# A change to a kernel

A Trainium2 kernel in raw Bass. Each change is traced through the code before it is run; then its result is given, and at the end why.

## The inputs

The reference program's inputs, by name, type and shape:

~~~text
L0_attn_x: float32 [4, 1024, 128]
L0_attn_Wq: float32 [128, 128]
L0_attn_Wk: float32 [128, 128]
L0_attn_Wv: float32 [128, 128]
L0_attn_Wo: float32 [128, 128]
L0_attn_W_down_kv: float32 [128, 32]
L0_attn_W_up_k: float32 [32, 128]
L0_attn_W_up_v: float32 [32, 128]
L0_ffn_w_router: float32 [128, 8]
L0_ffn_fc1_w: float32 [8, 128, 256]
L0_ffn_fc2_w: float32 [8, 128, 128]
L0_ffn_gate_w: float32 [128, 256]
L0_ffn_up_w: float32 [128, 256]
L0_ffn_down_w: float32 [256, 128]
~~~

## The kernel

This version passes the check below. Parts that the changes do not touch are left out, as marked.

~~~python
from contextlib import ExitStack
import numpy as np
import concourse.bass as bass
from concourse import mybir
F32 = mybir.dt.float32
F32R = mybir.dt.float32r
BF16 = mybir.dt.bfloat16
I32 = mybir.dt.int32
U32 = mybir.dt.uint32
ALU = mybir.AluOpType
ACT = mybir.ActivationFunctionType
AX_X = mybir.AxisListType.X
P = 128
HEADS = 16
HD = 8
CLAMP = 10000.0
DECAY_RATE = 0.01 * 0.01
EPS = 1e-5
SCORE_LIMIT = 40.0
SUM_LIMIT = 1e16
NPART = 2
GROUPS = [(0, 3, 0, 32), (3, 6, 32, 64), (6, 7, 64, 80)]
GROUP = GROUPS[-1][1]
BLOCKS = GROUPS[-1][3]
def shape_constants(S, D):
    pos = np.arange(S, dtype=np.float64) - S // 2
    rows = np.stack([np.exp(-DECAY_RATE * pos), np.exp(DECAY_RATE * pos)]).astype(np.float32)
    j, i = np.arange(P)[:, None].astype(np.float64), np.arange(P)[None, :].astype(np.float64)
    diag = np.exp(-2 * DECAY_RATE * np.maximum(j - i, 0.0))
    head_sum = np.zeros((P, 32))
    head_sum[np.arange(D), np.arange(D) // HD] = 1.0
    lane = np.tile(np.arange(8, dtype=np.float64), (P, 4))
    product = np.arange(P) // HD % (NPART * NPART)
    sign = -np.stack([product // NPART, product % NPART], axis=1)
    rows_of = [np.tril(np.ones((8, 8)), -1), np.tril(np.ones((GROUP, GROUP)), -1), P * np.arange(GROUP * 4), np.arange(BLOCKS)]
    pack = np.concatenate([np.eye(P), diag, head_sum, lane, np.triu(np.ones((P, P)), 1), np.ones((P, P))]
                          + [np.tile(r.reshape(1, -1), (P, 1)) for r in rows_of] + [sign], axis=1).astype(np.float32)
    c = np.arange(2 * S - P, dtype=np.float64)[None, :]
    band = np.exp(-DECAY_RATE * np.abs(c - j - (S - P))).astype(np.float32)
    return rows, pack, band
def block_kernel(nc, x, Wq, Wk, Wv, Wo, Wd, Wuk, Wuv, Wr, fc1, fc2, gate_w, up_w, down_w,
                 decay_rows, const_pack, decay_band, out):
    B, S, D = x.shape
    L = Wd.shape[1]
    E, _, F2 = fc1.shape
    F = F2 // 2
    NT = S // P
    HALF = S // 2
    CT = HALF // P
    NCH = B * 2
    QUADS = HEADS // 4
    NQ = NCH * QUADS
    TPC = QUADS * NT
    TILES = NCH * TPC
    NE = E + gate_w.shape[1] // F
    UB = 4
    UNITS = BLOCKS // UB
    HROWS = NPART * NPART * HD
    SCALE = float(np.float32(1.0) / (np.sqrt(np.float32(D)) + np.float32(1e-8)))
    NORM_LIMIT = (SCORE_LIMIT / SCALE) ** 2
    assert D == P and HEADS * HD == P and F == P and S == 1024 and NE == E + 2 and 4 * HROWS == P and E == 8
    for c0, c1, b0, b1 in GROUPS:
        assert (b1 - b0) * P >= 2 * HALF * (c1 - c0) + (E - 1) * (P - 1) and b0 % UB == b1 % UB == 0
    x_half = x.rearrange("b (h t p) d -> (b h) p t d", h=2, p=P)
    out_half = out.rearrange("b (h t p) d -> (b h) p t d", h=2, p=P)
    stack_dram = nc.dram_tensor("stack_dram", (2, NCH, HEADS * HROWS, 2 * HALF), F32, kind="Internal").ap()
    sorted_dram = nc.dram_tensor("sorted_dram", (BLOCKS * P, D), F32, kind="Internal").ap()
    result_dram = nc.dram_tensor("result_dram", (BLOCKS * P, D), F32, kind="Internal").ap()
    expert_dram = nc.dram_tensor("expert_dram", (E, P, 3 * F), F32, kind="Internal").ap()
    raw_dram = nc.dram_tensor("raw_dram", (2, P, S), F32, kind="Internal").ap()
    with ExitStack() as ctx:
        def sb(name, shape, dt=F32):
            return ctx.enter_context(nc.sbuf_tensor(name, shape, dt))
        def sem(name):
            return ctx.enter_context(nc.semaphore(name))
# ... lines 76 to 78 left out
        V = sb("V", [P, 2, NT, HEADS // 2, 3 * (HD + 1)])
# ... lines 80 to 120 left out
        before = cpk[:, 2 * P + 64:3 * P + 64]
# ... lines 122 to 124 left out
        def const_row(n):
            at[0] += n
            return cpk[:, at[0] - n:at[0]]
# ... lines 128 to 132 left out
        AHEAD = 4
# ... lines 134 to 145 left out
        YD, GD = len(y_blk), len(gathered)
# ... lines 147 to 158 left out
        ps = ctx.enter_context(nc.psum_tensor("ps", [P, 8, HALF], F32))
        bank = [ps[:, n, :] for n in range(8)]
        SLOTS, OUT_BANK, SIDE_BANK, BANKS = 3, 6, 7, 8
# ... lines 162 to 179 left out
        scores_ready, diag_done, exp_done, pv_done, o_evacuated = (sem(n) for n in (
            "scores_ready", "diag_done", "exp_done", "pv_done", "o_evacuated"))
        side_ready, side_kept = sem("side_ready"), sem("side_kept")
        chosen_ready, slots_ready = sem("chosen_ready"), sem("slots_ready")
        ring_ready, ring_by_dve, ring_by_act = sem("ring_ready"), sem("ring_by_dve"), sem("ring_by_act")
# ... lines 185 to 201 left out
        def crossing(c, kt):
            return kt // CT == c % 2
        crossings = [0]
        for n in range(2 * TILES):
            c, kt = n // 2 // TPC, n // 2 % NT
            crossings.append(crossings[-1] + crossing(c, kt))
        def side_places(c):
# ... lines 209 to 220 left out
            if c == 0:
                places.update({("v", 1): (1,), ("operand", 0): (2,), ("operand", 1): (3,), ("operand", 2): (4,), ("operand", 3): (5,),
                               ("operand", 4): (6,), ("k", 1): (7,), ("q", 1): (9,), ("xT", p): (11, 12), ("norm", 0): (13,), ("q", p): (14,),
                               ("k", p): (15, 16), ("v", p): (17, 18), ("norm", 1): (23,)})
            if c == NCH - 2:
                places["flag", 0] = (14,)
            gone = [n for n in places if n[0] in ("xT", "q", "k", "v", "norm") and p >= NCH and n[1] > 1
                    or n[0] in ("a", "wo", "x", "lg", "cnt") and d < 0 or n[0] == "cnt" and d >= GROUP or n[0] == "o" and n[1] < 0]
            for n in gone:
                del places[n]
            return dict(sorted(places.items(), key=lambda item: item[1]))
        def side_names(c):
            return list(side_places(c))
        numbers = {}
        for c in range(NCH):
            for name in side_names(c):
                numbers[name] = len(numbers) + 1
        SIDE_TOTAL = len(numbers)
        LAST = NCH - 1
        def piece(kind, *numbers):
            return [(kind,) + (n if isinstance(n, tuple) else (n,)) for n in numbers]
        work = piece("shared", 0) + piece("unit", *range(10)) + piece("shared", 1) + piece("unit", 10, 11) + piece("shared", 2)
        work += piece("unit", 12, 13) + piece("shared", 3) + piece("unit", 14, 15, 16) + piece("shared", 4) + piece("unit", 17, 18, 19)
        work += piece("shared", 5, 6) + piece("dense", *((LAST, e) for e in range(E))) + piece("shared", LAST)
        assert len(work) == UNITS + NCH + E * (NCH - GROUP) and [w[1] for w in work if w[0] == "unit"] == list(range(UNITS))
        FIRST_UNITS = GROUPS[0][3] // UB
        LAST_STEPS = {0: "o", 1: "a", 2: "wo", 6: "x", 8: "lg"}
        FINISH_AT = {0: (14, 15, 16), 1: (17, 18, 19), 2: (20, 21, 22), 3: (25, 26, 27), 4: (28, 29, 30), 5: (31, 32, 33), 6: (35, 36, 36), LAST: (36, 36, 36)}
        FINISH_ORDER = list(FINISH_AT)
        ROWS_AT = [22, 23, 31, 32, 35, 36, 36, 36]
        ring = {}
        def ring_names(k):
            names = []
            if k + 1 < len(work) and work[k + 1][0] == "unit":
                names += [("T",) + work[k + 1]]
            if k < len(work):
                w = work[k]
                for i in range(2 if w[0] == "shared" else 1):
                    names += [("p",) + w + (i,), ("g",) + w + (i,)]
            if k:
                names += [("dn",) + work[k - 1]]
            if k in LAST_STEPS:
                names += [("last", LAST_STEPS[k])]
            return names
        by_engine = {"dve": 0, "act": 0}
        for k in range(len(work) + 1):
            for name in ring_names(k):
                eng = "act" if name[0] in ("T", "p") or name[:2] == ("dn", "unit") else "dve"
                by_engine[eng] += 1
                ring[name] = (len(ring) + 1, eng, by_engine[eng])
        ring_order = list(ring)
        def fetch_after(c, i):
            n = [ring["dn", "unit", b1 // UB - 1][0] + (2 * CT * (c - c0) + i) * 3 // 2 for c0, c1, b0, b1 in GROUPS if c0 <= c < c1][0]
            k = FINISH_AT[c][0]
            return min(n, (ring[("g",) + work[k] + (0,)] if k < len(work) else ring[("dn",) + work[k - 1]])[0])
        def ring_bank(name):
            return bank[ring[name][0] % BANKS]
        pairs = [name[1:] for name in ring_order if name[0] == "p"]
        pair_no = {w: i for i, w in enumerate(pairs)}
        def pair_user(i):
            return ("dn",) + pairs[i][:-1]
        at = [0]
        def unit_weights(u):
            return w_first[u].rearrange("p (k n) -> p k n", k=UB) if u in w_first else wblk[u % AHEAD]
        def unit_rows(u):
            return x_first.get(u, x_blk[u % AHEAD])
        def small_tile(n, *dims):
            at[0] += n
            v = small[:, at[0] - n:at[0]]
            return v.rearrange("p (c k) -> p c k", c=CT) if dims else v
# ... lines 291 to 296 left out
        top_i = small_tile(CT * 8, 1).bitcast(U32)
        weights = [small_tile(CT * 8, 1) for _ in range(NCH - GROUP)]
        stats2 = [small_tile(CT * 6, 1) for _ in range(2)]
        w1, w2 = ([small_tile(CT) for _ in range(NCH)] for _ in range(2))
# ... lines 301 to 305 left out
        def quad(Q):
            return (0, 2, 1, 3)[Q % QUADS]
        OPERANDS = [(0, 0, 0), (1, 0, 0), (1, 0, 1), (0, 0, 1), (1, 1, 1)]
        OPERAND_BANKS = [7, 3, 2, 5, 4]
        def operand(Q, i):
            n, h, v = OPERANDS[i]
            return keys[:, Q, h, v, :] if n else queries[:, Q, v, :]
        def operand_weights(Q, i):
            return wide_w[:, Q, OPERANDS[i][0], :]
        def quad_columns(Q, w):
            return w[:, quad(Q) * 4 * HD:(quad(Q) + 1) * 4 * HD].rearrange("p (h d) -> p h d", h=4).unsqueeze(2).to_broadcast([P, 4, NPART * NPART, HD])
        def wide(Q, n):
            return wide_w[:, Q, n, :].rearrange("p (h i d) -> p h i d", h=4, i=NPART * NPART)
        def operand_x(i):
            n, h, v = OPERANDS[i]
            return x_scaled[2 * h + (v ^ n)]
        def stack_rows(n, p, i):
            return stack_dram[n, p].rearrange("(h i d) s -> i h d s", h=HEADS, i=NPART * NPART)[i]
        def stage_part(n, p, i):
            a = i // NPART if n == 0 else i % NPART
            return stage[:, p % 2, n, a, :, :].rearrange("r v s -> r (v s)").bitcast(F32)
        def tok(t):
            return slice(t * P, (t + 1) * P)
        def by_tile(v):
            return v.rearrange("p (t d) -> p t d", t=CT)
        PARTS = NPART * NPART * 16
        @block.sync
        def _(sp):
            def load_x(p):
                sp.dma_start(by_tile(x_tok[:, p % 2, :]), x_half[p]).then_inc(x_loaded[p % 2], 16)
            def load_res(d):
                if d >= 2:
                    sp.wait_ge(side_kept, numbers["wo", d - 2])
                sp.dma_start(by_tile(x_res[:, d % 2, :]), x_half[d]).then_inc(res_loaded[d % 2], 16)
            def load_quad(Q):
                c, g, u = Q // QUADS, quad(Q), Q % 2
                rows = slice(g * P, (g + 1) * P)
                near, far, v = c % 2, 1 - c % 2, 1 - c % 2
                sp.dma_start(keys[:, u, near, :, :].rearrange("r v s -> r (v s)").bitcast(F32),
                             stack_dram[1, c, rows, :]).then_inc(stack_loaded[u], 16)
                sp.dma_start(keys[:, u, far, v, :].bitcast(F32),
                             stack_dram[1, c // 2 * 2 + far, rows, v * HALF:(v + 1) * HALF]).then_inc(stack_loaded[u], 16)
                sp.dma_start(queries[:, u, :, :].rearrange("r v s -> r (v s)").bitcast(F32),
                             stack_dram[0, c, rows, :]).then_inc(stack_loaded[u], 16)
            def store_parts(n, p, s, cols=slice(0, 2 * HALF)):
                for i in range(NPART * NPART):
                    sp.dma_start(stack_rows(n, p, i)[:, :, cols], stage_part(n, p, i)[:, cols]).then_inc(s, 16)
# ... lines 353 to 368 left out
            def load_registers(n):
                for j in range(len(block_reg), min(len(block_reg) + n, BLOCKS)):
                    block_reg.append(sp.value_load(block_e[0:1, j:j + 1], min_val=0, max_val=E - 1))
            def load_rows(u):
                sp.dma_start(unit_rows(u).rearrange("p (k d) -> p k d", k=UB),
                             sorted_dram[u * HALF:(u + 1) * HALF, :].rearrange("(k p) d -> p k d", p=P)).then_inc(unit_rows_loaded[u % AHEAD], 16)
            def load_weights(u):
                if u >= AHEAD:
                    sp.wait_ge(ring_ready, ring["dn", "unit", u - AHEAD][0])
                for k in range(UB):
                    sp.dma_start(unit_weights(u)[:, k, :], expert_dram[bass.ds(block_reg[u * UB + k], 1), :, :].rearrange("o p n -> (o p) n")).then_inc(blocks_loaded[u % AHEAD], 16)
            block_reg = []
            for Q in range(NQ):
# ... lines 382 to 394 left out
                if Q == 1:
# ... lines 396 to 402 left out
                    sp.dma_start(sorted_dram.rearrange("(u p r) d -> p u (r d)", p=P, r=UB),
                                 y_pre[:, :].unsqueeze(1).to_broadcast([P, UNITS, HALF])).then_inc(rows_cleared, 16)
                if g == 0:
                    load_res(c)
# ... lines 407 to 412 left out
                if c == NCH - 1:
                    sp.wait_ge(slots_ready, 2)
                    load_registers(8)
                if g == 3 and c == NCH - 3:
# ... lines 417 to 422 left out
                    sp.dma_start(dn_sb[:, E:NE, :], down_w.rearrange("(j i) h -> i j h", j=2)).then_inc(s_experts, 16)
            sp.wait_ge(rows_sent[0], 2 * GROUPS[0][1] * CT * 16)
            sp.wait_ge(split_by_pool, 2 * NCH - 4)
            load_rows(0)
            load_rows(1)
            sp.wait_ge(experts_joined, 32)
            load_weights(0)
            sp.wait_ge(side_kept, numbers["v", LAST])
            load_rows(2)
            load_rows(3)
            load_weights(1)
            sp.wait_ge(scores_ready, 2 * TILES)
            load_weights(2)
            sp.wait_ge(pv_done, TILES)
            load_weights(3)
            sp.wait_ge(slots_ready, 2 * len(GROUPS))
            for u in range(UNITS):
                if u + AHEAD < UNITS:
# ... lines 441 to 474 left out
        def _(pool):
            links = [0]
            def link(ins):
                links[0] += 1
                ins.then_inc(pool_chain, 1)
                pool.wait_ge(pool_chain, links[0])
            def rest(ins):
                links[0] += 1
                ins.then_inc(pool_chain, 1)
            def split(n, p, v):
                h = p % 2
                src, tab = qk[:, h, n, :], rows_sb[:, v ^ n, h * HALF:(h + 1) * HALF]
                hi, lo = (stage[:, h, n, a, v, :] for a in range(NPART))
                rest(nc.gpsimd.tensor_tensor(hi, src, tab, ALU.mult))
                link(nc.gpsimd.tensor_tensor(pool_f[:, v, :], src, tab, ALU.mult))
                rest(nc.gpsimd.tensor_tensor(lo, pool_f[:, v, :], hi.bitcast(F32), ALU.subtract))
            def split_end():
                pool.wait_ge(pool_chain, links[0])
                pool.sem_inc(split_by_pool, 1)
            def square(n, p):
                src = qk[:, p % 2, n, :]
                return nc.gpsimd.tensor_tensor(squares[:, n, :], src, src, ALU.mult)
            def squares_of(p):
                if p:
                    pool.wait_ge(side_kept, numbers["norm", p - 1])
                rest(square(0, p))
                square(1, p).then_inc(squared, 1)
            def ln1_rows(d):
                pool.wait_ge(var_ready, d + 1)
                link(nc.gpsimd.tensor_tensor(rstd, var, mhalf, ALU.pow))
                rows = by_tile(xn[:, d, :])
                link(nc.gpsimd.tensor_tensor(rows, by_tile(y_pre[:, :]), mv[:, :, 0:1].to_broadcast([P, CT, P]), ALU.subtract))
                nc.gpsimd.tensor_tensor(rows, rows, rstd.unsqueeze(2).to_broadcast([P, CT, P]), ALU.mult).then_inc(xn_ready, 1)
            def ln2_powers(i, n):
                pool.wait_ge(var2_ready, i + n)
                cols = slice(CT * i, CT * (i + n))
                means = mv2_all.rearrange("p (c k) -> p c k", k=2)[:, cols, 0]
                link(nc.gpsimd.tensor_tensor(rstd2_all[:, cols], var2_all[:, cols], mhalf_wide[:, 0:CT * n], ALU.pow))
                nc.gpsimd.tensor_tensor(shift2_all[:, cols], means, rstd2_all[:, cols], ALU.mult).then_inc(rstd2_ready, n)
            def gap_power(d):
                pool.wait_ge(gap_ready, d + 1)
                nc.gpsimd.tensor_tensor(gexp, ebase, gap, ALU.pow).then_inc(gexp_ready, 1)
            def send(k, begun, n):
                for s in range(2):
                    if n > 0:
                        pool.wait_ge(begun, n + 2 * s)
                    pool.indirect_dma_start(out=sorted_dram, out_offset=bass.IndirectOffsetOnAxis(ap=slots[:, s, k:k + 1], axis=0),
                                            in_=xn[:, k // CT, tok(k % CT)], in_offset=None,
                                            bounds_check=BLOCKS * P - 1, oob_is_err=False).then_inc(rows_sent[[k < c1 * CT for c0, c1, b0, b1 in GROUPS].index(True)], 16)
            def fetch(c):
                rows = [b1 * P for c0, c1, b0, b1 in GROUPS if c0 <= c < c1][0]
                if c >= GD:
                    pool.wait_ge(combined, c - GD + 1)
                for t in range(CT):
                    for s in range(2):
                        pool.wait_ge(ring_ready, fetch_after(c, 2 * t + s))
                        pool.indirect_dma_start(out=gathered[c % GD][:, s, tok(t)], out_offset=None, in_=result_dram[0:rows, :],
                                                in_offset=bass.IndirectOffsetOnAxis(ap=slots[:, s, c * CT + t:c * CT + t + 1], axis=0),
                                                bounds_check=rows - 1, oob_is_err=False).then_inc(results_gathered[c % GD], 16)
            nc.gpsimd.memset(mhalf_wide, -0.5).then_inc(consts_done, 1)
            nc.gpsimd.memset(ebase, float(np.e)).then_inc(consts_done, 1)
            def first_parts(n, p, triangles):
                for v in triangles:
                    split(n, p, v)
                pool.wait_ge(pool_chain, links[0])
                pool.sem_inc(first_split, 1)
            pool.wait_ge(s_wq, 16)
            for Q in range(2):
                nc.gpsimd.tensor_copy(wide(Q, 0), quad_columns(Q, Wq_sb)).then_inc(weights_wide, 1)
            pool.wait_ge(fold_copied, 3)
            nc.gpsimd.tensor_copy(wide(1, 1), quad_columns(1, wfold[:, 2, :])).then_inc(weights_wide, 1)
            pool.wait_ge(s_rows, 32)
            pool.wait_ge(first_kept, 3)
            first_parts(1, 0, (0, 1))
            pool.wait_ge(first_kept, 4)
            first_parts(0, 0, (0, 1))
            pool.wait_ge(side_kept, numbers["k", 1])
            first_parts(1, 1, (1,))
            squares_of(0)
            first_parts(1, 1, (0,))
            pool.wait_ge(side_kept, numbers["q", 1])
            first_parts(0, 1, (0, 1))
            squares_of(1)
            pool.wait_ge(consts_done, 3)
            for c in range(NCH):
                d, p = c - 1, c + 2
                if c == NCH - 1:
                    pool.wait_ge(slots_ready, 3)
                    for k in range(12, 15):
                        send(k, exp_done, 2 * (TPC * c + 4 + 2 * (k - 12)))
                if c == NCH - 2:
                    for k in range(2, 10):
                        send(k, exp_done, 2 * (TPC * c + 2 * k - 3))
                if p < NCH:
                    pool.wait_ge(side_kept, numbers["q", p])
                    if p < 4:
                        pool.wait_ge(first_stored, 3 * PARTS)
                    if p == 3:
                        pool.wait_ge(second_stored, 2 * PARTS)
                    elif p >= 4:
                        pool.wait_ge(parts_stored[p % 2], (p // 2 - 1) * 2 * PARTS)
                    split(0, p, 0)
                    split(0, p, 1)
                    split_end()
                    pool.wait_ge(side_kept, numbers["k", p])
                    squares_of(p)
                if d >= 0:
                    ln1_rows(d)
                if c == NCH - 2:
                    for k in range(10, 12):
                        send(k, exp_done, 2 * (TPC * c + 2 * k - 1))
                if c == NCH - 1:
                    for k in range(15, 19):
                        send(k, exp_done, 2 * (TPC * c + 12 + 2 * (k - 15)))
                if p < NCH:
                    split(1, p, 0)
                    split(1, p, 1)
                    split_end()
                if d >= 0:
                    gap_power(d)
                if c == NCH - 1:
                    for k in range(19, 24):
                        send(k, exp_done, 2 * (TPC * c + 21 + 2 * (k - 19)))
                if c == NCH - 3:
                    pool.wait_ge(rows_cleared, 16)
                    pool.wait_ge(slots_ready, 1)
                    for k in range(2):
                        send(k, exp_done, 2 * (TPC * c + 28 + 2 * k))
            pool.wait_ge(slots_ready, 5)
            for k in range(24, 28):
                send(k, exp_done, 2 * (TILES - 1) if k == 24 else 0)
            ln1_rows(LAST)
            gap_power(LAST)
            def units_stored(n):
                for buf in range(YD):
                    pool.wait_ge(results_stored[buf], 16 * len(range(buf, n, YD)))
            for c in range(GROUP):
                for c0, c1, b0, b1 in GROUPS:
                    if c == c0:
                        units_stored(b1 // UB)
                fetch(c)
                if c in (2, 5, 6):
                    ln2_powers({2: 0, 5: 2, 6: 4}[c], 2)
            pool.wait_ge(side_kept, numbers["flag", 0])
            fits = pool.value_load(flag[0:1, 0:1], min_val=0, max_val=P)
            ln2_powers(NCH - 2, 2)
            with pool.If(fits < P):
                pool.wait_ge(fast_over, 1)
                for d in range(NCH):
                    pool.wait_ge(gf_dve, 28 * d + 2)
                    nc.gpsimd.tensor_tensor(rstd, var, mhalf, ALU.pow).then_inc(gf_pool, 1)
                    pool.wait_ge(gf_dve, 28 * d + 5)
                    nc.gpsimd.tensor_tensor(gexp, ebase, gap, ALU.pow).then_inc(gf_pool, 1)
                    pool.wait_ge(gf_dve, 28 * d + 27)
                    nc.gpsimd.tensor_tensor(rstd2[0], var2[0], mhalf, ALU.pow).then_inc(gf_pool, 1)
        @block.scalar
        def _(act):
            act.dma_start(Wkv_sb[:, 0, :], Wk).then_inc(s_wkv, 16)
            act.dma_start(Wkv_sb[:, 1, :], Wv).then_inc(s_wkv, 16)
            act.dma_start(Wd_sb[:, :], Wd).then_inc(s_wkv, 16)
            act.dma_start(Wu_sb[:, 0, :], Wuk).then_inc(s_wkv, 16)
            act.dma_start(Wu_sb[:, 1, :], Wuv).then_inc(s_wkv, 16)
            act.dma_start(Wq_sb[:, :], Wq).then_inc(s_wq, 16)
            def keep_fold(k, dst, src):
                act.wait_ge(fold_done, k)
                nc.scalar.activation(dst, src, ACT.Copy).then_inc(fold_copied, 1)
            def keep_xT(h):
                act.wait_ge(first_turned, h + 1)
                nc.scalar.activation(xT[:, h, :], bank[h], ACT.Copy).then_inc(first_kept, 1)
            def round_operand(i):
                act.wait_ge(first_made, i + 1)
                nc.scalar.activation(operand(0, i), bank[OPERAND_BANKS[i]], ACT.Copy).then_inc(first_rounded, 1)
            def keep_first(k, n):
                act.wait_ge(first_ready, k)
                nc.scalar.activation(qk[:, 0, n, :], bank[k - 1], ACT.Copy).then_inc(first_kept, 1)
# ... lines 650 to 663 left out
            def exponential(n):
                m, j, s = n // 2, n % 2, n % SLOTS
                if m >= 3 and j == 0:
                    act.wait_ge(pv_done, m - 2)
                if crossing(m // TPC, m % NT):
                    act.wait_ge(diag_done, crossings[n + 1])
                else:
                    act.wait_ge(scores_ready, n + 1)
                nc.scalar.activation(probs[:, m % 3, 2 * j:2 * j + 2, :], ps[:, 2 * s:2 * s + 2, :], ACT.Exp, scale=SCALE).then_inc(exp_done, 1)
            for n in range(2 * TILES):
                exponential(n)
            def rows_out(i):
                c = FINISH_ORDER[i]
                act.wait_ge(rstd2_ready, i + 1)
                for t in range(CT):
                    last = nc.scalar.activation(acc[c][:, tok(t)], acc[c][:, tok(t)], ACT.Identity, bias=shift2[c][:, t:t + 1], scale=rstd2[c][:, t:t + 1])
                last.then_inc(out_ready, 1)
            def load_rows(u):
                for n, (c0, c1, b0, b1) in enumerate(GROUPS):
                    if n and u * UB == b0:
                        act.wait_ge(rows_sent[n], 2 * (c1 - c0) * CT * 16)
                act.dma_start(unit_rows(u).rearrange("p (k d) -> p k d", k=UB),
                              sorted_dram[u * HALF:(u + 1) * HALF, :].rearrange("(k p) d -> p k d", p=P)).then_inc(unit_rows_loaded[u % AHEAD], 16)
            def store_results(u):
                act.wait_ge(ring_by_act, ring["dn", "unit", u][2])
                act.dma_start(result_dram[u * HALF:(u + 1) * HALF, :].rearrange("(k p) d -> p k d", p=P),
                              y_blk[u % YD].rearrange("p (k d) -> p k d", k=UB)).then_inc(results_stored[u % YD], 16)
            act.wait_ge(pv_done, TILES)
            rows_done, unstored = 0, None
            for name in ring_order:
                while ring[name][0] > ring[("dn",) + work[ROWS_AT[rows_done] - 1]][0]:
                    rows_out(rows_done)
                    rows_done += 1
                number, eng, count = ring[name]
                if eng != "act":
                    continue
                act.wait_ge(ring_ready, number)
                if name[0] == "T":
                    nc.scalar.activation(xT_blk[:, name[2] % 2, :], ring_bank(name), ACT.Copy).then_inc(ring_by_act, 1)
                    u = name[2] + AHEAD
                    if u < UNITS:
                        load_rows(u)
                elif name[0] == "p":
                    i = pair_no[name[1:]]
                    if i >= 3:
                        act.wait_ge(ring_by_dve, ring[("g",) + pairs[i - 3]][2])
                    nc.scalar.activation(silu[:, i % 3, :], ring_bank(name), ACT.Silu).then_inc(ring_by_act, 1)
                else:
                    u = name[2]
                    if u >= YD:
                        act.wait_ge(results_stored[u % YD], 16 * (u // YD))
                    nc.scalar.activation(y_blk[u % YD], ring_bank(name), ACT.Copy).then_inc(ring_by_act, 1)
                if unstored is not None:
                    store_results(unstored)
                unstored = name[2] if name[:2] == ("dn", "unit") else None
            for i in range(rows_done, NCH):
                rows_out(i)
            act.wait_ge(side_kept, numbers["flag", 0])
            fits = act.value_load(flag[0:1, 0:1], min_val=0, max_val=P)
            with act.If(fits < P):
                act.wait_ge(fast_over, 1)
                for b in range(B):
                    with act.Fori(0, HEADS * NT) as n:
                        act.wait_ge(g_chain, n * 9 + (b * HEADS * NT * 9 + 7))
                        nc.scalar.activation(g_probs, g_scores, ACT.Exp, bias=g_stat[:, 0:1],
                                             accum_out=g_stat[:, 1:2]).then_inc(g_act, 1)
                    for d in (2 * b, 2 * b + 1):
                        for e in range(NE):
                            act.wait_ge(gf_pe, 24 * d + 5 + 2 * e)
                            nc.scalar.activation(silu[:, 0, :], bank[0], ACT.Silu).then_inc(gf_act, 1)
        @block.tensor
        def _(pe):
            mm = nc.tensor.matmul
            def turn(dst, src, tiles=range(CT)):
                for t in tiles:
                    last = nc.tensor.transpose(dst[:, tok(t)], src[:, tok(t)], ident)
                return last
            def first_operand(i):
                mm(bank[OPERAND_BANKS[i]], operand_weights(0, i), operand_x(i), start=True, stop=True).then_inc(first_made, 1)
# ... lines 743 to 773 left out
            def scores(n):
# ... lines 775 to 783 left out
                if n >= SLOTS:
                    pe.wait_ge(exp_done, n - SLOTS + 1)
                cut = min(max(kt * P - c % 2 * HALF, 0), HALF)
                for v, lo, hi in ((1, 0, cut), (0, cut, HALF)):
# ... lines 788 to 794 left out
            def outputs(m):
# ... lines 796 to 801 left out
                if kt == 0 and half == 0 and Q:
                    pe.wait_ge(o_evacuated, Q // 2)
                pe.wait_ge(exp_done, 2 * m + 2)
                for i in range(4):
                    last = mm(bank[OUT_BANK][32 * i:32 * i + 2 * (HD + 1), :],
# ... lines 807 to 810 left out
            def side(name):
                count[0] += 1
                assert numbers[name] == count[0], name
                if count[0] > 1:
                    pe.wait_ge(side_kept, count[0] - 1)
                return bank[SIDE_BANK]
            def out_project(dst, tiles=range(CT)):
                for t in tiles:
                    last = mm(dst[:, tok(t)], aT[:, tok(t)], Wo_sb[:, :], start=True, stop=True)
                return last
            def route(dst, d, tiles=range(CT)):
                for t in tiles:
                    last = mm(dst[:, t * E:(t + 1) * E], xnT[:, d, tok(t)], Wr_sb[:, :], start=True, stop=True)
                return last
# ... lines 825 to 884 left out
            def place(name):
# ... lines 886 to 888 left out
                if ring_count[0] <= BANKS:
# ... lines 890 to 893 left out
                    else:
                        pe.wait_ge(exp_done, 2 * TILES)
                else:
                    number, eng, k = ring[ring_order[ring_count[0] - 1 - BANKS]]
                    pe.wait_ge(ring_by_act if eng == "act" else ring_by_dve, k)
                return bank[n]
            def turn_block(u):
                dst = place(("T", "unit", u))
                pe.wait_ge(unit_rows_loaded[u % AHEAD], 16 * (u // AHEAD + 1))
                turn(dst, unit_rows(u)).then_inc(ring_ready, 1)
            def up(w, i, k):
                dst = place(("pg"[k],) + w + (i,))
                if w[0] == "unit":
                    u = w[1]
                    pe.wait_ge(ring_by_act, ring["T", "unit", u][2])
                    pe.wait_ge(blocks_loaded[u % AHEAD], UB * 16 * (u // AHEAD + 1))
                    for b in range(UB):
                        last = mm(dst[:, tok(b)], unit_weights(u)[:, b, k * F:(k + 1) * F], xT_blk[:, u % 2, tok(b)], start=True, stop=True)
                else:
# ... lines 913 to 915 left out
                    last = mm(dst, up_sb[:, e, k * F:(k + 1) * F], xnT[:, c, :], start=True, stop=True)
                last.then_inc(ring_ready, 1)
            def down(w):
                dst = place(("dn",) + w)
                hids = [hid[:, i % 4, :] for i, pair in enumerate(pairs) if pair[:-1] == w]
                pe.wait_ge(ring_by_dve, ring[("g",) + w + (len(hids) - 1,)][2])
                for t in range(CT):
# ... lines 923 to 926 left out
                    else:
                        mm(dst[:, tok(t)], hids[0][:, tok(t)], dn_sb[:, E, :], start=True, stop=False)
                        last = mm(dst[:, tok(t)], hids[1][:, tok(t)], dn_sb[:, E + 1, :], start=False, stop=True)
                last.then_inc(ring_ready, 1)
            def last_step(k):
                what = LAST_STEPS[k]
# ... lines 933 to 945 left out
                else:
                    pe.wait_ge(ring_by_dve, ring["last", "x"][2])
                    last = route(dst, LAST)
                last.then_inc(ring_ready, 1)
            pe.wait_ge(s_experts, 5 * 16)
            for k in range(len(work) + 1):
# ... lines 952 to 1021 left out
        def _(dve):
# ... lines 1023 to 1025 left out
            def rest(ins):
                links[0] += 1
                ins.then_inc(dve_chain, 1)
            def link(ins):
                rest(ins)
                dve.wait_ge(dve_chain, links[0])
            def keep_values(p, src):
                for half in range(2):
                    rest(copy(V[:, p // 2 % 2, CT * (p % 2):CT * (p % 2 + 1), :, 2 * half * (HD + 1):2 * half * (HD + 1) + HD],
                              src.rearrange("r (t w k d) -> r w t k d", t=CT, w=2, k=HEADS // 2)[:, half]))
                return nc.vector.bn_stats(vstat[:, p, :], src)
# ... lines 1037 to 1048 left out
            def scale_x(h, k):
                dve.wait_ge(first_kept, h + 1)
                tt(x_scaled[2 * h + k], xT[:, h, :], rows_sb[:, k, h * HALF:(h + 1) * HALF], ALU.mult).then_inc(scaled, 1)
            def second_parts(dst, src, i):
                return stt(dst, dst.bitcast(F32), sign[:, OPERANDS[i][0]:OPERANDS[i][0] + 1], src, ALU.mult, ALU.add)
            def first_operand(i):
                dve.wait_ge(first_rounded, i + 1)
                second_parts(operand(0, i), bank[OPERAND_BANKS[i]], i).then_inc(first_operands, 1)
# ... lines 1057 to 1062 left out
            def taken(name):
                count[0] += 1
                assert numbers[name] == count[0], name
                dve.wait_ge(side_ready, count[0])
                return bank[SIDE_BANK]
            def keep(name, dst):
                copy(dst, taken(name)).then_inc(side_kept, 1)
# ... lines 1070 to 1082 left out
            def aggregate(st, m, v, s, negated=None):
                for t in range(CT):
                    last = nc.vector.bn_aggr(m[:, t, :], st[:, t, :])
                link(last)
                if negated is not None:
                    link(ts(negated, negated, -1.0, None, ALU.mult))
                ts(v, m[:, :, 1], EPS, None, ALU.add).then_inc(s, 1)
            def statistics(src, st, m, v, s, negated=None):
                for t in range(CT):
                    last = nc.vector.bn_stats(st[:, t, :], src[:, tok(t)])
                link(last)
                aggregate(st, m, v, s, negated)
            def normal_rows(dst, src, m, r):
                for t in range(CT):
                    last = ts(dst[:, tok(t)], src[:, tok(t)], m[:, t, 0:1], r[:, t:t + 1], ALU.subtract, ALU.mult)
                return last
            def add_residual(src, d):
                dve.wait_ge(res_loaded[d % 2], 16 * (d // 2 + 1))
                if d:
                    dve.wait_ge(xn_ready, d)
                return tt(y_pre[:, :], src, x_res[:, d % 2, :], ALU.add)
            def keep_logits(b):
                return copy(logits, b[:, 0:CT * E].rearrange("t (c e) -> t c e", c=CT))
            def route_first():
                for t in range(CT):
                    last = nc.vector.max(top8[:, t, :], logits[:, t, :])
                link(last)
                return tt(gap, top8[:, :, 1], top8[:, :, 0], ALU.subtract)
            def route_lanes(d):
                for t in range(CT):
                    last = nc.vector.max_index(top_i[:, t, :], top8[:, t, :], logits[:, t, :])
                link(last)
                link(copy(idx_f, top_i))
                lanes = lane8.rearrange("t (c e) -> t c e", c=CT)
                for s in range(2):
                    rest(tt(onehot[:, s, d, :, :], lanes, idx_f[:, :, s:s + 1].to_broadcast([P, CT, E]), ALU.is_equal))
                dve.wait_ge(dve_chain, links[0])
            def route_weights(d):
                link(ts(w2[d], gexp, 1.0, None, ALU.add))
                link(nc.vector.reciprocal(w1[d], w2[d]))
                link(tt(w2[d], gexp, w1[d], ALU.mult))
            def route_dense(d, wts):
                rest(tt(eq1, onehot[:, 0, d, :, :], w1[d].unsqueeze(2).to_broadcast([P, CT, E]), ALU.mult))
                link(tt(eq2, onehot[:, 1, d, :, :], w2[d].unsqueeze(2).to_broadcast([P, CT, E]), ALU.mult))
                return tt(wts, eq1, eq2, ALU.add)
            def choose(d):
                link(tt(running[:, 1:CT + 1, :], onehot[:, 0, d, :, :], onehot[:, 1, d, :, :], ALU.add))
                for t in range(2, CT):
                    link(tt(running[:, t, :], running[:, t, :], running[:, t - 1, :], ALU.add))
                tt(running[:, CT, :], running[:, CT, :], running[:, CT - 1, :], ALU.add).then_inc(chosen_ready, 1)
# ... lines 1133 to 1135 left out
            def order_counts(c0, c1):
                n = c1 - c0
                totals, off = counts[:, c0:c1, CT, :], chunk_off_all[:, c0:c1, :]
                r = room[:, 0:n * E * n].rearrange("p (c e k) -> p c e k", c=n, e=E)
                earlier = before_c.rearrange("p (c k) -> p c k", c=GROUP)[:, c0:c1, c0:c1]
                link(tt(r, totals.rearrange("p k e -> p e k").unsqueeze(1).to_broadcast([P, n, E, n]),
                        earlier.unsqueeze(2).to_broadcast([P, n, E, n]), ALU.mult))
                link(reduce(off, r, AX_X, ALU.add))
                link(tt(total, off[:, n - 1, :], totals[:, n - 1, :], ALU.add))
            def order_blocks(c0, c1):
                n, off = c1 - c0, chunk_off_all[:, c0:c1, :]
                r = room[:, 0:E * n * 4].rearrange("p (e k) -> p e k", e=E)
                link(tt(r, total.unsqueeze(2).to_broadcast([P, E, n * 4]), steps[:, 0:n * 4].unsqueeze(1).to_broadcast([P, E, n * 4]), ALU.is_gt))
                link(reduce(blocks, r, AX_X, ALU.add))
                r = room[:, 0:E * E].rearrange("p (e k) -> p e k", e=E)
                link(tt(r, blocks.unsqueeze(1).to_broadcast([P, E, E]), before_e.rearrange("p (e k) -> p e k", e=E), ALU.mult))
                link(reduce(first_block, r, AX_X, ALU.add))
                rest(tt(past, first_block, blocks, ALU.add))
                link(stt(off, first_block.unsqueeze(1).to_broadcast([P, n, E]), float(P), off, ALU.mult, ALU.add))
            def order_rows(c0, c1, b0):
                n, off = c1 - c0, chunk_off_all[:, c0:c1, :]
                places = counts[:, c0:c1, 0:CT, :]
                link(tt(places, places, off.unsqueeze(2).to_broadcast([P, n, CT, E]), ALU.add))
                r = room[:, 0:2 * n * CT * E].rearrange("p (s c t e) -> p s c t e", s=2, c=n, t=CT)
                for s in range(2):
                    rest(tt(r[:, s], places, onehot[:, s, c0:c1, :, :], ALU.mult))
                dve.wait_ge(dve_chain, links[0])
                f = f_blocks[:, 0:2 * n * CT]
                link(reduce(f, room[:, 0:2 * n * CT * E].rearrange("p (k e) -> p k e", e=E), AX_X, ALU.add))
                ts(slots[:, :, c0 * CT:c1 * CT], f.rearrange("p (s k) -> p s k", s=2), float(b0 * P), None, ALU.add).then_inc(slots_ready, 1)
            def order_experts(b0, b1):
                n = b1 - b0
                r = room[:, 0:n * E].rearrange("p (k e) -> p k e", e=E)
                link(tt(r, past.unsqueeze(1).to_broadcast([P, n, E]), block_no[:, 0:n].unsqueeze(2).to_broadcast([P, n, E]), ALU.is_le))
                link(reduce(f_blocks[:, 0:n], r, AX_X, ALU.add))
                ts(block_e[:, b0:b1], f_blocks[:, 0:n], float(E - 1), None, ALU.min).then_inc(slots_ready, 1)
            def keep_norms(p):
                b = taken(("norm", p))
                rest(nc.vector.reduce_max(nmax[:, 0, p:p + 1], b[0:64, :], AX_X))
                nc.vector.reduce_sum(nmax[:, 1, p:p + 1], b[0:64, :], AX_X).then_inc(side_kept, 1)
# ... lines 1176 to 1188 left out
            def fix_diagonal(n):
                m, s = n // 2, n % SLOTS
                c, kt = m // TPC, m % NT
                if not crossing(c, kt):
                    return
                dve.wait_ge(scores_ready, n + 1)
                d = ps[:, 2 * s:2 * s + 2, tok(kt % CT)]
                tt(d, d, diag_fix.unsqueeze(1).to_broadcast([P, 2, P]), ALU.mult).then_inc(diag_done, 1)
            def evacuate(R):
                dve.wait_ge(pv_done, 2 * NT * (R + 1))
                copy(osb[:, R % 2, :], bank[OUT_BANK]).then_inc(o_evacuated, 1)
# ... lines 1200 to 1293 left out
            def from_ring(name):
                number, eng, k = ring[name]
                dve_count[0] += 1
                assert (eng, k) == ("dve", dve_count[0]), name
                dve.wait_ge(ring_ready, number)
                return ring_bank(name)
            def hidden(w):
                i = pair_no[w]
                b = from_ring(("g",) + w)
                dve.wait_ge(ring_by_act, ring[("p",) + w][2])
                if i >= 4:
                    dve.wait_ge(ring_ready, ring[pair_user(i - 4)][0])
                tt(hid[:, i % 4, :], silu[:, i % 3, :], b, ALU.mult).then_inc(ring_by_dve, 1)
            def add_down(w):
                b = from_ring(("dn",) + w)
                c = w[1]
                if w[0] == "shared":
                    if c >= GROUP:
                        dve.wait_ge(ring_by_dve, ring["dn", "dense", c, E - 1][2])
                    tt(acc[c], b, xn[:, c, :] if c < GROUP else acc[c], ALU.add).then_inc(ring_by_dve, 1)
                    return
                e = w[2]
# ... lines 1316 to 1321 left out
            def last_step(k):
# ... lines 1323 to 1328 left out
                elif what == "wo":
                    add_residual(b, LAST).then_inc(ring_by_dve, 1)
                    dve.wait_ge(ring_by_dve, ring["last", "wo"][2])
                    statistics(y_pre[:, :], stats, mv, var, var_ready)
                elif what == "x":
                    copy(xnT[:, LAST, :], b).then_inc(ring_by_dve, 1)
                else:
                    keep_logits(b).then_inc(ring_by_dve, 1)
# ... lines 1337 to 1343 left out
            def combine(c, s):
                if s == 0:
                    dve.wait_ge(results_gathered[c % GD], 2 * CT * 16 * (c // GD + 1))
                    dve.wait_ge(ring_by_dve, ring["dn", "shared", c][2])
                for t in range(CT):
                    last = stt(acc[c][:, tok(t)], gathered[c % GD][:, s, tok(t)], (w1, w2)[s][c][:, t:t + 1], acc[c][:, tok(t)], ALU.mult, ALU.add)
                if s == 0:
                    rest(last)
                    half_summed[c] = links[0]
                else:
                    last.then_inc(combined, 1)
            half_summed = {}
            def ln2_statistics(c):
                assert FINISH_ORDER[finished[0]] == c
                finished[0] += 1
                statistics(acc[c], stats2[finished[0] % 2], mv2[c], var2[c], var2_ready, mv2[c][:, :, 0])
            for k in range(len(work) + 1):
# ... lines 1361 to 1367 left out
                for c, steps_at in FINISH_AT.items():
# ... lines 1369 to 1373 left out
                    if steps_at[2] == k:
                        if c < GROUP:
                            dve.wait_ge(combined, c + 1)
                        else:
                            dve.wait_ge(ring_by_dve, ring["dn", "shared", c][2])
                        ln2_statistics(c)
            dve.wait_ge(side_kept, numbers["flag", 0])
# ... lines 1381 to 1403 left out
                                def g_link(ins):
                                    k[0] += 1
                                    ins.then_inc(g_chain, 1)
                                    dve.wait_ge(g_chain, n * 9 + (base * 9 + 1 + k[0]))
# ... lines 1408 to 1456 left out
_INS = ["L0_attn_x", "L0_attn_Wq", "L0_attn_Wk", "L0_attn_Wv", "L0_attn_Wo", "L0_attn_W_down_kv", "L0_attn_W_up_k",
        "L0_attn_W_up_v", "L0_ffn_w_router", "L0_ffn_fc1_w", "L0_ffn_fc2_w", "L0_ffn_gate_w", "L0_ffn_up_w", "L0_ffn_down_w"]
def kernel(**inputs):
# ... lines 1460 to 1465 left out
    for name, a in [(n, inputs[n]) for n in _INS] + list(consts.items()):
        a = np.ascontiguousarray(a)
        arrays[f"in_{name}"] = a
        args.append(nc.dram_tensor(f"in_{name}", a.shape, mybir.dt.from_np(a.dtype), kind="ExternalInput").ap())
    out = nc.dram_tensor("out_0", shape, F32, kind="ExternalOutput").ap()
# ... lines 1471 to 1474 left out
~~~

## The check

Each version is built for the chip and then run in the instruction-level simulator with its race detector on. The run must end, and the outputs must be finite and agree with the reference within bounds. A version can fail by a data race, a semaphore race, a deadlock, NaN or inf, wrong values, a read of memory that it has not written, or a refusal by the build. The simulator fills memory that was never written with NaN and refuses most reads of bytes that still belong to an earlier tile.

## Change 1, to the kernel above

~~~diff
--- before.py
+++ after.py
@@ -19,7 +19,7 @@
 SCORE_LIMIT = 40.0
 SUM_LIMIT = 1e16
 NPART = 2
-GROUPS = [(0, 3, 0, 32), (3, 6, 32, 64), (6, 7, 64, 80)]
+GROUPS = [(0, 3, 0, 32), (3, 7, 32, 72)]
 GROUP = GROUPS[-1][1]
 BLOCKS = GROUPS[-1][3]
 def shape_constants(S, D):
@@ -239,15 +239,15 @@
         LAST = NCH - 1
         def piece(kind, *numbers):
             return [(kind,) + (n if isinstance(n, tuple) else (n,)) for n in numbers]
-        work = piece("shared", 0) + piece("unit", *range(10)) + piece("shared", 1) + piece("unit", 10, 11) + piece("shared", 2)
-        work += piece("unit", 12, 13) + piece("shared", 3) + piece("unit", 14, 15, 16) + piece("shared", 4) + piece("unit", 17, 18, 19)
+        work = piece("shared", 0) + piece("unit", *range(8)) + piece("shared", 1, 2) + piece("unit", 8, 9) + piece("shared", 3)
+        work += piece("unit", 10, 11, 12) + piece("shared", 4) + piece("unit", *range(13, UNITS))
         work += piece("shared", 5, 6) + piece("dense", *((LAST, e) for e in range(E))) + piece("shared", LAST)
         assert len(work) == UNITS + NCH + E * (NCH - GROUP) and [w[1] for w in work if w[0] == "unit"] == list(range(UNITS))
         FIRST_UNITS = GROUPS[0][3] // UB
         LAST_STEPS = {0: "o", 1: "a", 2: "wo", 6: "x", 8: "lg"}
-        FINISH_AT = {0: (14, 15, 16), 1: (17, 18, 19), 2: (20, 21, 22), 3: (25, 26, 27), 4: (28, 29, 30), 5: (31, 32, 33), 6: (35, 36, 36), LAST: (36, 36, 36)}
+        FINISH_AT = {0: (14, 15, 16), 1: (17, 18, 19), 2: (20, 21, 22), 3: (28, 29, 30), 4: (33, 33, 33), LAST: (34, 34, 34), 5: (34, 34, 34), 6: (34, 34, 34)}
         FINISH_ORDER = list(FINISH_AT)
-        ROWS_AT = [22, 23, 31, 32, 35, 36, 36, 36]
+        ROWS_AT = [22, 23, 31, 32, 34, 34, 34, 34]
         ring = {}
         def ring_names(k):
             names = []
@@ -558,10 +558,6 @@
             pool.wait_ge(consts_done, 3)
             for c in range(NCH):
                 d, p = c - 1, c + 2
-                if c == NCH - 1:
-                    pool.wait_ge(slots_ready, 3)
-                    for k in range(12, 15):
-                        send(k, exp_done, 2 * (TPC * c + 4 + 2 * (k - 12)))
                 if c == NCH - 2:
                     for k in range(2, 10):
                         send(k, exp_done, 2 * (TPC * c + 2 * k - 3))
@@ -583,27 +579,27 @@
                 if c == NCH - 2:
                     for k in range(10, 12):
                         send(k, exp_done, 2 * (TPC * c + 2 * k - 1))
-                if c == NCH - 1:
-                    for k in range(15, 19):
-                        send(k, exp_done, 2 * (TPC * c + 12 + 2 * (k - 15)))
                 if p < NCH:
                     split(1, p, 0)
                     split(1, p, 1)
                     split_end()
                 if d >= 0:
                     gap_power(d)
-                if c == NCH - 1:
-                    for k in range(19, 24):
-                        send(k, exp_done, 2 * (TPC * c + 21 + 2 * (k - 19)))
                 if c == NCH - 3:
                     pool.wait_ge(rows_cleared, 16)
                     pool.wait_ge(slots_ready, 1)
                     for k in range(2):
                         send(k, exp_done, 2 * (TPC * c + 28 + 2 * k))
-            pool.wait_ge(slots_ready, 5)
-            for k in range(24, 28):
-                send(k, exp_done, 2 * (TILES - 1) if k == 24 else 0)
-            ln1_rows(LAST)
+            pool.wait_ge(slots_ready, 3)
+            first = GROUPS[0][1] * CT
+            for k in range(first, GROUP * CT):
+                i = 2 * (k - first)
+                if i < 8:
+                    send(k, exp_done, 2 * (TPC * LAST + 24 + i) if i >= 4 else 0)
+                else:
+                    send(k, ring_ready, (i - 8) * 3 // 2)
+                if k == first + 9:
+                    ln1_rows(LAST)
             gap_power(LAST)
             def units_stored(n):
                 for buf in range(YD):
@@ -613,11 +609,11 @@
                     if c == c0:
                         units_stored(b1 // UB)
                 fetch(c)
-                if c in (2, 5, 6):
-                    ln2_powers({2: 0, 5: 2, 6: 4}[c], 2)
+                if c in (2, 4, 6):
+                    ln2_powers(c - 2, 3 if c == 6 else 2)
             pool.wait_ge(side_kept, numbers["flag", 0])
             fits = pool.value_load(flag[0:1, 0:1], min_val=0, max_val=P)
-            ln2_powers(NCH - 2, 2)
+            ln2_powers(NCH - 1, 1)
             with pool.If(fits < P):
                 pool.wait_ge(fast_over, 1)
                 for d in range(NCH):
~~~

### Trace

1. The hunks in order.
 - `GROUPS`: two groups instead of three, the second `(3, 7, 32, 72)`. It sets `BLOCKS`, `UNITS`, the DRAM buffers, `rows_sent` indices and `slots_ready` totals.
 - `work`, `FINISH_AT`, `ROWS_AT`: a new ring order, so new numbers for `ring_ready`, `ring_by_act`, `ring_by_dve` and the banks.
 - Pool loop: removes the sends of k = 12..14, with a wait on `slots_ready` 3.
 - Pool loop: removes the sends of k = 15..18 and 19..23, paced by `exp_done`.
 - Pool after the loop: one loop sends k = 12..27 after `slots_ready` 3, paced by `exp_done` and then by `ring_ready`; `ln1_rows(LAST)` moves inside it.
 - Pool tail: the calls of `ln2_powers` are regrouped.

2. Shapes of the new group. CT = 4, HALF = 512, UB = 4. The assertion needs 40 * 128 = 5120 >= 2 * 512 * 4 + 7 * 127 = 4985, which holds, and 32 and 72 are multiples of 4. BLOCKS = 72, so UNITS = 18. `GROUP` stays 7. The step row has 28 entries and `steps[:, 0:n * 4]` takes 16. `order_experts` takes `room[:, 0:320]` and `f_blocks[:, 0:40]`, against 256 and 32 before. The allocation lines of `room` and `f_blocks` are left out, so their size is not decided here.

3. Length of `work`. It has 1 + 8 + 2 + 2 + 1 + 3 + 1 + 5 + 2 + 8 + 1 = 34 entries, and the assertion wants 18 + 8 + 8 * 1 = 34. Units run 0..17 in order. Both parts hold. `FINISH_AT` ends at 34, where `fetch_after` takes the `dn` branch for k = len(work), a name that exists.

4. `slots_ready`. Each group gives one increment in `order_rows` and one in `order_experts`, so the total is 4. Pool waits for 1 and for 3 (the second group's rows), and sync for 2 and `2 * len(GROUPS)` = 4. The calls to the order functions are left out. The printed counts match.

5. `rows_sent`. Group 0 holds k = 0..11: k = 0..1 at c = 5, k = 2..11 at c = 6. That is 24 DMAs and 384, which sync awaits. Group 1 is k = 12..27, 32 DMAs of 16, so 512. The reader is ACT's `load_rows`: `act.wait_ge(rows_sent[n], 2 * (c1 - c0) * CT * 16)`, 2 * 4 * 4 * 16 = 512, when `u * UB == b0`, that is u = 8. It therefore needs the very last send, k = 27 with s = 1.

6. What the sends wait for. With `first` = 12, i = 2 * (k - 12).
 - k = 12, 13 wait for nothing; k = 14, 15 wait for `exp_done` values within the attention part.
 - k = 16 gives n = 0, no wait. k = 17 gives n = 3, waits 3 and 5.
 - k = 21 gives i = 18, n = 15, waits 15 and 17, followed by `ln1_rows(LAST)`.
 - k = 24 gives i = 24, n = 24, waits 24 and 26. k = 25 gives 27 and 29.
 - k = 27 gives i = 30, n = 33, waits 33 and 35.
 So all the sends are out only when `ring_ready` reaches 35. Does anything before ring number 35 need them?

7. Ring numbers by `ring_names`, for the new `work` (k = 0 shared 0, k = 1..8 units 0..7).
 - k = 0: T u0 1, p 2, g 3, p 4, g 5, last o 6.
 - k = 1: T u1 7, p u0 8, g u0 9, dn shared 0 10, last a 11.
 - k = 2: T u2 12, p u1 13, g u1 14, dn u0 15, last wo 16.
 - k = 3: T u3 17, p u2 18, g u2 19, dn u1 20.
 - k = 4: T u4 21, p u3 22, g u3 23, dn u2 24.
 - k = 5: T u5 25, p u4 26, g u4 27, dn u3 28.
 - k = 6: T u6 29, p u5 30, g u5 31, dn u4 32, last x 33.
 - k = 7: T u7 34, p u6 35.

8. ACT at number 21. It copies T u4 and increments `ring_by_act`, then runs `u = name[2] + AHEAD` = 8 and `load_rows(8)`, which meets the wait for `rows_sent[1]` >= 512. The wait stands in ACT's own program order, ahead of its work for p u3 (number 22). The Trainium skill's PSUM page calls the ScalarE queue strict FIFO, and nothing printed lets the p u3 activation pass that wait.

9. How far PE gets meanwhile. p u3 and g u3 (22, 23) need the xT copy of u3, which ACT made at number 17. dn u2 (24) needs g u2, whose silu came at 18. T u5 (25) reuses the bank of 17, and its rows were requested after T u1. p u4 (26) needs T u4's copy, already made, and the bank of 18. g u4 (27) reuses the bank of 19. Then `down` for unit 3 (28) runs `pe.wait_ge(ring_by_dve, ring[("g",) + w + ...][2])`, the DVE product g u3. In `hidden`, DVE waits `dve.wait_ge(ring_by_act, ring[("p",) + w][2])`, the silu of p u3, which ACT has not reached. Number 28 therefore is never issued, and `ring_ready` stops at 27 at most.

10. Pool against that value. k = 24 passes (24 and 26) and k = 25, s = 0 passes at 27. k = 25, s = 1 needs 29. Pool stops with 27 group-1 DMAs sent, so `rows_sent[1]` is at most 27 * 16 = 432, below 512. The circle closes: ACT waits for Pool, Pool for PE's number 29, PE for DVE's g u3, and DVE for ACT's p u3. Can another route raise one of these? `ring_ready` rises only through PE's ring steps, in ring order (`place` counts along `ring_order`; it is partly left out), and only `send` increments `rows_sent[1]`. None does. The removed code sent group 1 paced by `exp_done`, which does not depend on the ring.

11. The other changes. `ln1_rows(LAST)` after k = 21 needs var_ready 8, from last wo at 16, before the stall. The `ln2_powers` calls cover 0..1, 2..3, 4..6 and 7, eight columns in all; they lie after the stall. The first group's fetches come after it as well.

12. Weighing. The cycle in steps 8 to 10 follows from printed lines and fixed counts and does not depend on timing. The sizes of `room` and `f_blocks` remain an unseen risk of an earlier refusal, but nothing printed supports one. The forecast is a deadlock between ACT's load of unit 8's rows and Pool's ring-paced sends.

Verdict before the run: it deadlocks (chance of passing: 3 in 100).

### Result

The version deadlocked.

~~~text
DeadlockException: Deadlock detected!
simulate(): machine quiescent with 21 timeline(s) still parked — deadlock:
  Core 0: ACT waits for PL, PL waits for PE, PE waits for DVE, DVE waits for ACT.
  The program has branches, so an instruction said to be still to come may never run.
  Core 0: ACT is stuck at I-3700 (DMACopy, kernel.py:681): rows_sent1 (Sem110) is 432 and must be >= 512. PL I-2022 (DMACopy, kernel.py:521) would add 16, but comes 1 instruction after I-2021, where PL is stuck; 4 more instructions would add to it.
  Core 0: PL is stuck at I-2021 (RegisterMove, just before kernel.py:521): ring_ready (Sem148) is 27 and must be >= 29. PE I-8109 (Matmult, kernel.py:920) would add 1, but comes 3 instructions after I-8106, where PE is stuck; 113 more instructions would add to it.
  Core 0: PE is stuck at I-8106 (Matmult, kernel.py:920): ring_by_dve (Sem149) is 9 and must be >= 10. DVE I-11660 (TensorTensor, kernel.py:1302) would add 1, but comes 1 instruction after I-11659, where DVE is stuck; 53 more instructions would add to it.
  Core 0: DVE is stuck at I-11659 (EventSemaphore, just before kernel.py:1302): ring_by_act (Sem150) is 12 and must be >= 13. ACT I-3705 (Activatio
~~~

## Trying a fix

Trace steps 6 to 10 found it: ACT's wait for `rows_sent1` 512 (at 432) stands after number 21, while PL needs `ring_ready` 29 (at 27), PE `ring_by_dve` 10 and DVE `ring_by_act` 13. The cut message fits. The pace must end at or below 27; changing it keeps the merged group and `work`.

~~~diff
--- before.py
+++ after.py
@@ -598,5 +598,5 @@
                     send(k, exp_done, 2 * (TPC * LAST + 24 + i) if i >= 4 else 0)
                 else:
-                    send(k, ring_ready, (i - 8) * 3 // 2)
+                    send(k, ring_ready, i - 8)
                 if k == first + 9:
                     ln1_rows(LAST)
~~~

The sends of k = 16 to 27 now start from 0 to 22 and the last waits for 24, which PE reached in the failed run with ACT parked, so `rows_sent[1]` gets its 512. `ln1_rows(LAST)` follows a wait for 12 and needs the statistics after number 16, before 33. The later fetches, `ROWS_AT` and the regrouped `ln2_powers` also count out, but buffers in left-out lines, never exercised so far, may hide a race. A pass is more likely. Chance of passing: 77 in 100.

The patched version passed the check.

The run confirms that the version ends with correct values when the last send waits for 24; nothing was run on a chip. The patch cures the fault: it removes the dependence of Pool's sends on numbers behind ACT's wait, and keeps the merged group and `work`. It gives up the wider spacing of the sends over the ring. ACT still holds p u3 (22) until every send of the second group has landed; placing `load_rows(8)`, and with it the loads of units 9 to 11, later, but before the rows of unit 8 are needed, might be another mend.

## Why change 1 failed

The rule comes from the code: a wait in an engine's own stream must not depend on work that stands later in that stream, on any route through other engines.

Before the change, the sends of k = 12 to 23 were paced by `exp_done` and those of k = 24 to 27 began with the two `exp_done` waits of k = 24, for 510 and 512. None looked at the ring, and that protected ACT's wait in `load_rows`. A chip would hang too: the hang-debugging page of the Trainium skill names unsatisfiable semaphore waits as a cause.

The trace in hindsight. The forecast was right, and steps 8 to 10 decided it. One side count is false: step 11, "eight columns in all"; `cols = slice(CT * i, CT * (i + n))` over eight chunks gives 32 columns, without effect on the finding. Steps 2 and 4 left the allocations of `room` and `f_blocks` and the calls of the order functions open; the build accepted the sizes, and the patched version ran to its end with every `slots_ready` wait met. Step 10 relied on the partly left-out `place`, which the message bears out.

To carry over. When sends that feed a load are re-paced by a pipeline's own progress counter, number the pipeline and check that the last send's wait value can be reached without any work that stands behind that load on the loading engine, also on routes through other engines.
